# A change to a kernel

A Trainium2 kernel in raw Bass. Each change is traced through the code before it is run; then its result is given, and at the end why.

## The inputs

From the reference program:

~~~python
kernel_name = 'mk_prb_d1_jaxref_r8_335738'
_drawn_inputs = setup_inputs
def setup_inputs(seed: int=0):
    np.random.seed(seed)
    _w = jnp.asarray
    def _L0_attn_setup():
        import jax, jax.numpy as jnp
        import numpy as np
        B, T = (4, 256)
        D_MODEL = 128
        N_HEADS = 8
        HEAD_DIM = 32
        KV_LRANK = 64
        def _orthogonalize_per_head(w):
            chunks = w.reshape(N_HEADS, HEAD_DIM, D_MODEL)
            def ns(m):
                A = m @ m.T
                Bm = 1.5 * jnp.eye(HEAD_DIM, dtype=m.dtype) - 0.5 * A
                return Bm @ m
            return jax.vmap(ns)(chunks).reshape(w.shape)
        key = jax.random.key(seed)
        ks = jax.random.split(key, 6)
        def lin(k, out_dim, in_dim):
            bound = 1.0 / np.sqrt(in_dim)
            return jax.random.uniform(k, (out_dim, in_dim), jnp.float32, -bound, bound)
        Wq = _orthogonalize_per_head(lin(ks[0], N_HEADS * HEAD_DIM, D_MODEL))
        return {'x': jax.random.normal(ks[1], (B, T, D_MODEL), jnp.float32), 'Wq': Wq, 'Wkv_down': lin(ks[2], KV_LRANK, D_MODEL), 'Wk_up': lin(ks[3], N_HEADS * HEAD_DIM, KV_LRANK), 'Wv_up': lin(ks[4], N_HEADS * HEAD_DIM, KV_LRANK), 'Wo': lin(ks[5], D_MODEL, N_HEADS * HEAD_DIM)}
    _L0_attn_in = _L0_attn_setup()
    def _L0_ffn_setup():
        import jax, jax.numpy as jnp
        import numpy as np
        B, T, D, F, E = (4, 256, 128, 512, 8)
        key = jax.random.key(seed)
        k = jax.random.split(key, 7)
        x = jax.random.normal(k[0], (B, T, D), dtype=jnp.float32)
        wr = jax.random.normal(k[1], (D,), dtype=jnp.float32)
        br = jnp.zeros((), dtype=jnp.float32)
        W1 = jax.random.normal(k[2], (E, D, F), dtype=jnp.float32) * 0.02
        b1 = jnp.zeros((E, F), dtype=jnp.float32)
        W2 = jax.random.normal(k[3], (E, F, D), dtype=jnp.float32) * 0.02
        b2 = jnp.zeros((E, D), dtype=jnp.float32)
        return {'x': x, 'wr': wr, 'br': br, 'W1': W1, 'b1': b1, 'W2': W2, 'b2': b2}
    _L0_ffn_in = _L0_ffn_setup()
    _d = {'L0_attn_x': _L0_attn_in['x'], 'L0_attn_Wq': _L0_attn_in['Wq'], 'L0_attn_Wkv_down': _L0_attn_in['Wkv_down'], 'L0_attn_Wk_up': _L0_attn_in['Wk_up'], 'L0_attn_Wv_up': _L0_attn_in['Wv_up'], 'L0_attn_Wo': _L0_attn_in['Wo'], 'L0_ffn_wr': _L0_ffn_in['wr'], 'L0_ffn_br': _L0_ffn_in['br'], 'L0_ffn_W1': _L0_ffn_in['W1'], 'L0_ffn_b1': _L0_ffn_in['b1'], 'L0_ffn_W2': _L0_ffn_in['W2'], 'L0_ffn_b2': _L0_ffn_in['b2']}
    _x0 = _d['L0_attn_x']
    _d['L0_attn_x'] = jax.random.normal(jax.random.fold_in(jax.random.key(seed), 1), (32, 256, 128), dtype=_x0.dtype)
    del _x0
    return _d
def setup_inputs(seed=0):
    import zlib
    import numpy as np
    out = dict(_drawn_inputs(seed))
    spreads = {'L0_ffn_b1': (0.0, 0.8), 'L0_ffn_b2': (0.0, 0.8)}
    factors = {'L0_attn_Wq': 7.008,
     'L0_attn_Wkv_down': 4.32,
     'L0_attn_Wk_up': 6.992,
     'L0_attn_Wv_up': 4.04,
     'L0_attn_Wo': 4.083,
     'L0_ffn_wr': 6.754,
     'L0_ffn_W1': 8.0,
     'L0_ffn_W2': 8.0}
    for name, (base, spread) in spreads.items():
        noise = np.random.default_rng([zlib.crc32(name.encode()), seed]).standard_normal(out[name].shape)
        drawn = base * np.exp(spread * noise) if base else spread * noise
        out[name] = jnp.asarray(drawn.astype(out[name].dtype))
    for name, factor in factors.items():
        out[name] = (out[name] * factor).astype(out[name].dtype)
    return out
~~~

## The kernel

This version passes the check below. Parts that the changes do not touch are left out, as marked.

~~~python
from contextlib import ExitStack
import concourse.bass as bass
from concourse import mybir
P = 128
F32 = mybir.dt.float32
F16 = mybir.dt.float16
I32 = mybir.dt.int32
ALU = mybir.AluOpType
ACT = mybir.ActivationFunctionType
AX = mybir.AxisListType
WS = 16.0
EPS = 1e-5
def attention_moe_block(nc, x, wqT, wkvd, wkupT, wvupT, woT, wr, br, W1, b1T, W2, b2, out):
    B, T, D = x.shape
    HD = 32
    NH = wqT.shape[1] // HD
    R = wkvd.shape[0]
    E, _, F = W1.shape
    NTOK = B * T
    NC = NTOK // P
    SB = 4 * P
    NSB = NTOK // SB
    HG = 4
    NG = NH // HG
    NU = NSB * NG
# ... lines 26 to 36 stand in the diff
    SCALE = float(HD) ** -0.5
    assert T == 2 * P and D == P and SB == 2 * T and FC * P == F and R == 64
# ... lines 39 to 45 stand in the diff
        def sb(name, shape, dt):
            return ctx.enter_context(nc.sbuf_tensor(name, shape, dt))
        def sem(name):
            return ctx.enter_context(nc.semaphore(name))
# ... lines 50 to 55 left out
        stk = sb("stk", [P, 4, 2, HG, SB], F16)
# ... lines 57 to 59 left out
        vt = sb("vt", [P, 2, 4, NH * HD], F32)
# ... lines 61 to 73 left out
        sel = sb("sel", [P, E, P], F16)
        b1c = sb("b1c", [P, E * FC], F32)
        route = sb("route", [P, 184], F32)
# ... lines 77 to 89 stand in the diff
        wr_f, br_f = prob_f[:, 2176:2177], prob_f[:, 2304:2305]
        wr_i, wr_c, wr_d = prob_f[:, 2180:2181].bitcast(I32), prob_f[:, 2181:2182], prob_f[:, 2182:2183]
        b2_f = prob_f[:, 2432:2432 + D]
        stats = padd_f[:, 0:NC * 6].rearrange("p (c s) -> p c s", s=6)
        lnb = padd_f[:, 384:384 + NC * 6].rearrange("p (s c) -> p s c", c=NC)
        ones16 = padd_f[0:16, 768:768 + SB // 2].bitcast(F16)
# ... lines 96 to 106 stand in the diff
        n_e, nt_e, off_e, iota_e = (route[:, 96 + 8 * i:104 + 8 * i] for i in range(4))
        nt_i = route[:, 128:136].bitcast(I32)
# ... lines 109 to 114 stand in the diff
        h32 = xTl[:, 0:2048].bitcast(F32).rearrange("p (a n) -> p a n", a=2)
# ... lines 116 to 127 left out
        sp_small = sem("sp_small")
# ... lines 129 to 143 stand in the diff
        pe_fold = sem("pe_fold")
        dve_ws = sem("dve_ws")
        dve_stat = sem("dve_stat")
        dve_stat2 = sem("dve_stat2")
        dve_var = sem("dve_var")
        dve_ln = sem("dve_ln")
# ... lines 150 to 159 left out
        dve_rt = sem("dve_rt")
# ... lines 161 to 166 left out
        dve_ql = sem("dve_ql")
        dve_kl = sem("dve_kl")
        act_v = sem("act_v")
        sp_stk = [sem(f"sp_stk{i}") for i in range(4)]
        sp_ones = sem("sp_ones")
# ... lines 172 to 186 left out
        pool_scat = [sem(f"pool_scat{i}") for i in range(2)]
# ... lines 188 to 193 left out
        dve_fTl = sem("dve_fTl")
        pe_h = sem("pe_h")
        act_h32 = sem("act_h32")
# ... lines 197 to 199 left out
        dve_y = sem("dve_y")
# ... lines 201 to 216 left out
        def _(sp):
# ... lines 218 to 230 left out
                sp.dma_start(dst, src).then_inc(sp_small, 16)
# ... lines 232 to 241 stand in the diff
                    sp.wait_ge(dve_lw, e - EARLY - 1)
                sp.dma_start(lraw[i][:, 0:F], W1[e]).then_inc(sp_lw[i], 16)
                sp.dma_start(lraw[i][:, F:2 * F].rearrange("p (c d) -> p c d", c=FC),
                             W2[e].rearrange("(c p) d -> p c d", p=P)).then_inc(sp_lw[i], 16)
            def store_late(e):
                i = e % 2
                sp.wait_ge(dve_lw, e - EARLY + 1)
# ... lines 249 to 260 stand in the diff
            def load_stack(v, k):
                def part(row, side, src):
# ... lines 263 to 274 left out
            def store_out(s, chunk, row):
                sp.wait_ge(dve_out, s + 1)
                sp.dma_start(out_rows[bass.ds(row, SB), :].rearrange("(b p i) d -> p b i d", p=P, i=2),
                             acc[:, bass.ds(chunk, 4), :].rearrange("p (b i) d -> p b i d", i=2)).then_inc(sp_out, 16)
            def load_w2(e):
                g = 4 + e // 2
                sp.wait_ge(pool_scat[g % 2], 128 * (g // 2 + 1))
                if e >= EARLY:
# ... lines 283 to 298 stand in the diff
                    load_w2(first + 1)
# ... lines 300 to 324 left out
            def load_group(g):
                sp.dma_start(xs[:, 4 * (g % 2):4 * (g % 2) + 4, :],
# ... lines 327 to 333 stand in the diff
                if t >= NB:
                    sp.wait_ge(act_h32, t - NB + 1)
                sp.dma_start(w1_f[:, t % NB, :], wsplit[bass.ds(e, 1), :, 0:W1E // 2].squeeze(0)).then_inc(sp_w1[t % NB], 16)
            def first_weights():
# ... lines 338 to 344 stand in the diff
                sp.wait_ge(pe_fT, NB - 3)
                load_group(2)
# ... lines 347 to 353 stand in the diff
                        sp.wait_ge(pe_fT, t - 2)
                        load_group((t + 2) // 4)
# ... lines 356 to 383 stand in the diff
                body(it, 0, False, False)
# ... lines 385 to 396 left out
        def _(pool):
            c = [0]
            def step(ins):
                c[0] += 1
                ins.then_inc(pool_const, 1)
                pool.wait_ge(pool_const, c[0])
# ... lines 403 to 410 left out
            step(nc.gpsimd.affine_select(out=earlier, in_=earlier, compare_op=ALU.is_gt, fill=-1.0,
                                         base=0, pattern=[[1, P]], channel_multiplier=-1))
            step(nc.gpsimd.iota(iota_ei, pattern=[[1, E]], base=0, channel_multiplier=0))
# ... lines 414 to 430 stand in the diff
                step(nc.gpsimd.tensor_copy(wr_c, wr_i))
# ... lines 432 to 436 left out
            norm(0)
# ... lines 438 to 459 stand in the diff
                    pool.wait_ge(pool_scat[g % 2], 128 * (g // 2))
                nc.gpsimd.indirect_dma_start(
                    out=xsort, out_offset=bass.IndirectOffsetOnAxis(ap=pos[:, j:j + 1], axis=0),
                    in_=xn_all[:, j, :], in_offset=None).then_inc(pool_scat[g % 2], 16)
            def gather(s, i):
# ... lines 465 to 467 left out
                nc.gpsimd.indirect_dma_start(
                    out=yg[:, s % 2, i, :], out_offset=None, in_=ysort,
                    in_offset=bass.IndirectOffsetOnAxis(ap=pos[:, j:j + 1], axis=0)
                ).then_inc(pool_g[s % 2], 16)
# ... lines 472 to 478 stand in the diff
                        pool.wait_ge(sp_st[par], 16 * NT // 8)
                done = 0
                for n in range(8):
                    bb, h = n // 4, n % 4
                    if u < NU - 2 and n in (1, 3, 5, 6)[:3 + u // (NU // 2)]:
# ... lines 484 to 486 left out
# ... lines 487 to 492 stand in the diff
                        if j < NC:
# ... lines 494 to 497 left out
        def _(act):
# ... lines 499 to 502 left out
            def norm(s):
                for ch in (4 * s, 4 * s + 1):
                    ins = nc.scalar.activation(xn_all[:, ch, :], acc[:, ch, :], ACT.Identity,
                                               scale=lnb[:, 3, ch:ch + 1], bias=lnb[:, 4, ch:ch + 1])
                ins.then_inc(act_xn, 1)
            def evac(s):
# ... lines 509 to 520 stand in the diff
                    j = (k + 2) % 4
                    act.wait_ge(sp_stk[j], (v - 2 - j) * 24 + 96)
                nc.scalar.activation(split[:, k % 2, 1, :], bank[b], ACT.Copy,
                                     scale=1.0 / WS).then_inc(act_qh, 1)
            def k_high(v, k, b=7):
# ... lines 526 to 529 left out
                nc.scalar.activation(split[:, k % 2, 2, :], bank[b], ACT.Copy,
# ... lines 531 to 537 stand in the diff
                if not isinstance(v, int) or v >= 4:
                    act.wait_ge(pe_pv, v * 2 - 4 - 2 * (k % 2))
                nc.scalar.activation(vt[:, (k // 2) % 2, 2 * (k % 2):2 * (k % 2) + 2, :].rearrange("p a c -> p (a c)"),
                                     bank[6], ACT.Copy, scale=1.0 / WS).then_inc(act_v, 1)
# ... lines 542 to 557 left out
            def max_T(w, b=4):
# ... lines 559 to 561 left out
                nc.scalar.activation(mT[0:16, :], bank[b][:, 0:64].bitcast(F16)[0:16, :],
                                     ACT.Copy).then_inc(act_mT, 1)
            def late_weights(e):
# ... lines 565 to 578 stand in the diff
                    if qk:
# ... lines 580 to 589 left out
# ... lines 590 to 597 stand in the diff
# ... lines 598 to 610 left out
            act.wait_ge(dve_ln, 1)
            norm(0)
            norm(1)
            norm(2)
# ... lines 615 to 624 stand in the diff
                    cast(b1c[:], b1c[:], WS)
                    cast(b2s[0:E, :], b2_f[0:E, :], WS)
                    cast(b2s[32:32 + E, :], b2_f[32:32 + E, :], WS)
# ... lines 628 to 633 stand in the diff
                    root(2)
# ... lines 635 to 637 left out
                if s == 5:
# ... lines 639 to 660 stand in the diff
                body(it, False, False)
# ... lines 662 to 665 left out
# ... lines 666 to 671 stand in the diff
            V.memset(b2s[:], 0.0).then_inc(dve_set, 1)
            c = [0]
            def step(ins):
                c[0] += 1
                ins.then_inc(dve_keys, 1)
                dve.wait_ge(dve_keys, c[0])
            def statistics(s):
                if s < 4:
                    dve.wait_ge(sp_x0[s], 16)
                else:
                    dve.wait_ge(sp_x[s // 4], 16)
                for ch in range(4 * s, 4 * s + 4):
                    V.bn_stats(stats[:, ch:ch + 1, :], acc[:, ch:ch + 1, :]).then_inc(dve_stat, 1)
            def variance(q):
                ch = slice(q * NC // 4, (q + 1) * NC // 4)
                dve.wait_ge(dve_stat, (q + 1) * NC // 4)
                me, m2e, mo, m2o = (stats[:, ch, i] for i in (1, 2, 4, 5))
                V.tensor_tensor(lnb[:, 5, ch], me, mo, ALU.add).then_inc(dve_stat2, 1)
                V.tensor_tensor(lnb[:, 2, ch], m2e, m2o, ALU.add).then_inc(dve_stat2, 1)
                step(V.tensor_tensor(lnb[:, 0, ch], me, mo, ALU.subtract))
                step(V.tensor_tensor(lnb[:, 1, ch], lnb[:, 0, ch], lnb[:, 0, ch], ALU.mult))
                step(V.tensor_scalar(lnb[:, 1, ch], lnb[:, 1, ch], 0.25, EPS, ALU.mult, ALU.add))
                dve.wait_ge(dve_stat2, 2 * q + 2)
                V.tensor_scalar(lnb[:, 0, ch], lnb[:, 5, ch], 0.5, None, ALU.mult)
                V.scalar_tensor_tensor(lnb[:, 1, ch], lnb[:, 2, ch], 1.0 / D, lnb[:, 1, ch],
                                       ALU.mult, ALU.add).then_inc(dve_var, 1)
            def scale_bias(q):
# ... lines 699 to 705 stand in the diff
            def low_T(s):
                dve.wait_ge(act_xTh, s + 1)
                cols = slice(s * SB, (s + 1) * SB)
                V.tensor_tensor(xTl[:, cols], bank[2 + s % 3], xTh[:, cols], ALU.subtract).then_inc(dve_xTl, 1)
# ... lines 710 to 720 left out
            def weight_lows():
# ... lines 722 to 725 left out
                low(wk_s[:, 1, :], bank[6][:, 0:256], wk_s[:, 0, :], WS)
# ... lines 727 to 746 stand in the diff
                    V.tensor_tensor_scan(cum.rearrange("p e c -> p (e c)"), place,
                                         bank[5], 0.0, ALU.mult, ALU.add).then_inc(dve_rank, 1)
# ... lines 749 to 760 left out
                if part == 4:
# ... lines 762 to 767 stand in the diff
                if part == 6:
# ... lines 769 to 772 left out
            def tile_experts(part):
                if part == 0:
                    dve.wait_ge(pe_v, 6)
                    step(V.tensor_tensor(cmp, ct_e.unsqueeze(1).broadcast_to([P, 88, E]),
                                         iota_t.unsqueeze(2).broadcast_to([P, 88, E]), ALU.is_le))
                else:
                    step(V.reduce_sum(tsum, cmp, AX.X))
                    step(V.tensor_scalar(tsum, tsum, float(E - 1), None, ALU.min))
                    V.tensor_copy(texp[:], tsum).then_inc(dve_rt, 1)
            def row_max(w, n, k):
                dve.wait_ge(pe_s, 8 * w + n + 1)
                bb, h = n // 4, n % 4
                col = 4 * h + 2 * bb
                if n == 0 and (not isinstance(w, int) or w >= 2):
                    dve.wait_ge(pe_mT, w - 1)
                V.tensor_reduce(negm[:, k % 2, col:col + 2], bank[n % 2].rearrange("p (a c) -> p a c", a=2),
                                AX.X, ALU.max, negate=True).then_inc(dve_max, 1)
# ... lines 790 to 826 left out
            def late_low(e):
                i = e % 2
                dve.wait_ge(act_lw, e - EARLY + 1)
                V.scalar_tensor_tensor(lblk[i][:, :, 1, :], lraw[i].rearrange("p (b n) -> p b n", b=8), WS,
                                       lblk[i][:, :, 0, :], ALU.mult, ALU.subtract).then_inc(dve_lw, 1)
            def body(it, half, first, last):
                for k in range(UPI):
                    u = unit_of(it, k)
                    f = first and k == 0
# ... lines 836 to 857 stand in the diff
# ... lines 858 to 886 left out
            def y_out(t):
                dve.wait_ge(pe_y, t + 1)
                if t % 4 == 0 and t >= 8:
                    dve.wait_ge(sp_st[t // 4 % 2], t // 8 * 16)
                V.reduce_sum(ys[:, t % 8, :], bank[2 + t % 2][:, 0:2 * D].rearrange("p (a d) -> p d a", a=2), AX.X
                             ).then_inc(dve_y, 1)
# ... lines 893 to 903 left out
# ... lines 904 to 917 stand in the diff
                    scale_bias(2)
                    statistics(12)
                if s == 4:
                    k_low(1, 1)
                    q_low(1, 1)
                    statistics(13)
# ... lines 924 to 939 stand in the diff
            key_add(NU // 2 - 1, 7, 2)
            for t in range(2):
# ... lines 942 to 957 stand in the diff
# ... lines 958 to 965 left out
        def _(pe):
# ... lines 967 to 972 left out
            def proj_q(v, sbv, k, b=6):
                cols, toks = slice(k % 2 * P, (k % 2 + 1) * P), bass.ds(sbv * SB, SB)
                split_mm(bank[b], wq_s[:, 0, cols], wq_s[:, 1, cols], xTh[:, toks], xTl[:, toks]
                         ).then_inc(pe_q, 1)
            def proj_k(v, sbv, k, b=7):
                cols, toks = slice(k % 2 * P, (k % 2 + 1) * P), bass.ds(sbv * SB, SB)
                split_mm(bank[b], wk_s[:, 0, cols], wk_s[:, 1, cols], xTh[:, toks], xTl[:, toks]
                         ).then_inc(pe_k, 1)
# ... lines 981 to 1078 left out
            def body(it, half, first, last):
                for k in range(UPI):
                    u = unit_of(it, k)
                    f = first and k == 0
                    qk = not (last and k >= 1)
                    nxt = not (last and k == 3)
# ... lines 1085 to 1102 stand in the diff
                            mm(bank[5], earlier, oh.rearrange("p e c -> p (e c)"), start=True, stop=True).then_inc(pe_rank, 1)
                        if n == 2 and half == 0 and first and k == 1:
                            pe.wait_ge(dve_rank, 2)
# ... lines 1106 to 1112 stand in the diff
                                pe.wait_ge(dve_acc, it * 2 + k // 2 - 1)
# ... lines 1114 to 1160 left out
            for s in range(3, NSB):
                token_T(s)
                if s == 3:
                    pe.wait_ge(dve_ws, 4)
# ... lines 1165 to 1171 stand in the diff
                    pe.wait_ge(dve_ql, 1)
# ... lines 1173 to 1181 left out
                if s == 14:
                    pe.wait_ge(dve_kl, 3)
                    transpose_max(0, 0, 7)
# ... lines 1185 to 1199 stand in the diff
            pe.wait_ge(dve_rt, 3)
            pe.wait_ge(dve_max, 8 * (NU // 2 - 1) + LEAD + 8)
            tok_T(0)
            tok_T(1)
            values(NU - 1, 3, 1, NU // 2)
# ... lines 1205 to 1223 stand in the diff
            body(NIT - 1, 1, False, True)
# ... lines 1225 to 1261 left out
~~~

## The check

Each version is built for the chip and then run in the instruction-level simulator with its race detector on. The run must end, and the outputs must be finite and agree with the reference within bounds. A version can fail by a data race, a semaphore race, a deadlock, NaN or inf, wrong values, a read of memory that it has not written, or a refusal by the build. The simulator fills memory that was never written with NaN and refuses most reads of bytes that still belong to an earlier tile.

## Change 1, to the kernel above

~~~diff
--- before.py
+++ after.py
@@ -26,11 +26,13 @@
     UPI = 4
     NIT = NU // UPI
     LEAD = 13
-    WSTEP = (6, 8, 10, 12)
+    WSTEP = (8, 10)
     EARLY = len(WSTEP)
-    LATE = 9
+    LATE_AT = {2: 7, 3: 9, 4: 10, 5: 11, 6: 12, 7: 13}
+    LATE = {u: e for e, u in LATE_AT.items()}
     FC = F // P
     NT = NC + E
+    NTC = NT - 1
     NB = 7
     W1E = 2 * F + 8
     WE = W1E + 2 * F
@@ -39,7 +41,7 @@
     assert NT % 4 == 0 and NU % (2 * UPI) == 0
     x_rows = x.rearrange("b t d -> (b t) d")
     out_rows = out.rearrange("b t d -> (b t) d")
-    xsort = nc.dram_tensor("xsort", (NT * P, D), F32).ap()
+    xsort = nc.dram_tensor("xsort", ((NT + 1) * P, D), F32).ap()
     ysort = nc.dram_tensor("ysort", (NT * P, D), F32).ap()
     wsplit = nc.dram_tensor("wsplit", (E, P, WE // 2), F32).ap()
     with ExitStack() as ctx:
@@ -77,13 +79,13 @@
         b2s = sb("b2s", [P, D], F16)
         pos = sb("pos", [P, NC], I32)
         texp = sb("texp", [P, 88], I32)
+        zpos = sb("zpos", [P, E], I32)
         stk_f = stk[:, :, :, :, :].rearrange("p a b c d -> p (a b c d)")
         prob_f = prob[:, :, :, :, :].rearrange("p a b c d -> p (a b c d)")
         padd_f = padd[:, :, :, :].rearrange("p a b c -> p (a b c)")
         wraw = stk_f[:, 12288:16384].bitcast(F32)
-        wstage = [wraw[:, 0:1024], wraw[:, 1024:2048], prob_f[:, 0:1024], prob_f[:, 2560:3584]]
-        wout_f = [stk_f[:, 8192:10240].bitcast(F32), stk_f[:, 10240:12288].bitcast(F32),
-                  vt[:, 1, :, :].rearrange("p a c -> p (a c)")]
+        wstage = [wraw[:, 0:1024], wraw[:, 1024:2048]]
+        wout_f = [prob_f[:, 0:1024], prob_f[:, 2560:3584]]
         wblk = [w.bitcast(F16).rearrange("p (b s n) -> p b s n", b=8, s=2) for w in wout_f]
         wq_f, wkup_f, wvup_f = prob_f[:, 1024:1280], prob_f[0:R, 1280:1536], prob_f[0:R, 1536:1792]
         wkvd_f = prob_f[0:R, 1792:1920]
@@ -96,11 +98,13 @@
         keys, kf, kgt, ef = (padd_f[:, 1024 + 64 * i:1088 + 64 * i] for i in range(4))
         ki = padd_f[:, 1280:1344].bitcast(I32)
         iota_ti = padd_f[:, 1472:1560].bitcast(I32)
+        iota_pi = padd_f[:, 1560:1561].bitcast(I32)
         oT_f = oT[:, :, :, :].rearrange("p a b c -> p (a b c)")
         zero = oT_f[:, 0:1024]
         oh = oT_f[:, 1024:1280].bitcast(F16).rearrange("p (e c) -> p e c", e=E)
         earlier = oT_f[:, 1280:1344].bitcast(F16)
         onesh = oT_f[:, 1344:1408].bitcast(F16)
+        ztile = oT_f[:, 1408:1536]
         cum = oT_f[:, 1536:2048].rearrange("p (e c) -> p e c", e=E)
         place = rinv[:, :, :].rearrange("p a t -> p (a t)")
         ct_e, iota_t, tsum = route[:, 0:8], route[:, 8:96], route[:, 96:184]
@@ -109,6 +113,7 @@
         iota_ei = route[:, 136:144].bitcast(I32)
         upto = route[:, 144:144 + E + 1]
         posf = route[:, 96:160]
+        iota_p, zposf = route[:, 160:161], route[:, 161:161 + E]
         cmp = xTh[:, 0:1408].bitcast(F32).rearrange("p (t e) -> p t e", e=E)
         xs = xTh[:, 0:2048].bitcast(F32).rearrange("p (a n) -> p a n", a=8)
         ys = xTh[:, 2048:4096].bitcast(F32).rearrange("p (a n) -> p a n", a=8)
@@ -129,15 +134,18 @@
         sp_x0 = [sem(f"sp_x0_{i}") for i in range(4)]
         sp_x = [sem(f"sp_x{i}") for i in range(4)]
         sp_zero = sem("sp_zero")
-        sp_w = [sem(f"sp_w{i}") for i in range(4)]
-        sp_ws = [sem(f"sp_ws{i}") for i in range(3)]
+        sp_w = [sem(f"sp_w{i}") for i in range(2)]
+        sp_ws = [sem(f"sp_ws{i}") for i in range(2)]
         sp_wf = sem("sp_wf")
         sp_lw = [sem(f"sp_lw{i}") for i in range(2)]
         sp_ls = [sem(f"sp_ls{i}") for i in range(2)]
         act_lw = sem("act_lw")
         dve_lw = sem("dve_lw")
         pool_const = sem("pool_const")
-        pool_lo = sem("pool_lo")
+        dve_wl = sem("dve_wl")
+        pool_var = sem("pool_var")
+        dve_oh = sem("dve_oh")
+        pool_zero = sem("pool_zero")
         act_w = sem("act_w")
         act_cast = sem("act_cast")
         dve_set = sem("dve_set")
@@ -232,10 +240,11 @@
             load_x(2)
             load_x(3)
             def load_weights(e):
-                sp.dma_start(wstage[e % 4][:, 0:F], W1[e]).then_inc(sp_w[e % 4], 16)
-                sp.dma_start(wstage[e % 4][:, F:2 * F].rearrange("p (c d) -> p c d", c=FC),
-                             W2[e].rearrange("(c p) d -> p c d", p=P)).then_inc(sp_w[e % 4], 16)
-            zrows = xsort.rearrange("(p n) d -> p (n d)", p=P)
+                sp.dma_start(wstage[e][:, 0:F], W1[e]).then_inc(sp_w[e], 16)
+                sp.dma_start(wstage[e][:, F:2 * F].rearrange("p (c d) -> p c d", c=FC),
+                             W2[e].rearrange("(c p) d -> p c d", p=P)).then_inc(sp_w[e], 16)
+            def store_zeros():
+                sp.dma_start(xsort[NC * P:NT * P, :].rearrange("(p n) d -> p (n d)", p=P), zero).then_inc(sp_zero, 16)
             def load_late(e):
                 i = e % 2
                 if e >= EARLY + 2:
@@ -249,12 +258,9 @@
                 sp.dma_start(wsplit[e, :, 0:F], lout[i][:, 0:F]).then_inc(sp_ls[i], 16)
                 sp.dma_start(wsplit[e, :, W1E // 2:], lout[i][:, F:2 * F]).then_inc(sp_ls[i], 16)
             def store_weights(e):
-                sp.wait_ge(pool_lo, e + 1)
-                sp.dma_start(wsplit[e, :, 0:F], wout_f[e % 3][:, 0:F]).then_inc(sp_ws[e % 3], 16)
-                sp.dma_start(wsplit[e, :, W1E // 2:], wout_f[e % 3][:, F:2 * F]).then_inc(sp_ws[e % 3], 16)
-            def store_zeros(first, count):
-                for i in range(first, first + count):
-                    sp.dma_start(zrows[:, i * 1024:(i + 1) * 1024], zero).then_inc(sp_zero, 16)
+                sp.wait_ge(dve_wl, e + 1)
+                sp.dma_start(wsplit[e, :, 0:F], wout_f[e][:, 0:F]).then_inc(sp_ws[e], 16)
+                sp.dma_start(wsplit[e, :, W1E // 2:], wout_f[e][:, F:2 * F]).then_inc(sp_ws[e], 16)
             def load_max(w, k):
                 sp.wait_ge(act_mT, w + 1)
                 sp.dma_start(stk[96:97, k % 4, 1, :, :], mT[0:16, :]).then_inc(sp_mrow, 16)
@@ -283,16 +289,15 @@
                     sp.wait_ge(sp_ls[e % 2], 32 * ((e - EARLY) // 2 + 1))
                 sp.dma_start(wf32[:, e * F:(e + 1) * F], wsplit[e, :, W1E // 2:]).then_inc(sp_wf, 16)
             def early_weights(u):
-                if u == LATE - 1:
+                if u == 6:
                     for par in range(2):
-                        sp.wait_ge(pool_scat[par], 128 * 2)
-                    load_late(EARLY)
-                    load_late(EARLY + 1)
-                for e in range(EARLY, E):
-                    if u == LATE + 1 + e - EARLY:
-                        store_late(e)
-                        if e + 2 < E:
-                            load_late(e + 2)
+                        sp.wait_ge(pool_scat[par], 128)
+                        load_late(EARLY + par)
+                if u - 1 in LATE:
+                    e = LATE[u - 1]
+                    store_late(e)
+                    if e + 2 < E:
+                        load_late(e + 2)
                 if u in (11, 12, 14):
                     first = {11: 0, 12: 2, 14: 4}[u]
                     load_w2(first)
@@ -327,7 +332,7 @@
                              xsort[4 * P * g:4 * P * (g + 1), :].rearrange("(c p) d -> p c d", p=P)
                              ).then_inc(sp_ld[g % 2], 16)
             def store_group(g):
-                sp.wait_ge(dve_y, 4 * g + 4)
+                sp.wait_ge(dve_y, min(4 * g + 4, NTC))
                 sp.dma_start(ysort[4 * P * g:4 * P * (g + 1), :].rearrange("(c p) d -> p c d", p=P),
                              ys[:, 4 * (g % 2):4 * (g % 2) + 4, :]).then_inc(sp_st[g % 2], 16)
             def load_w1(t, e):
@@ -338,7 +343,7 @@
                 sp.wait_ge(dve_rt, 3)
                 ex.extend(experts_of(0, 8, mybir.EngineType.SP))
                 for i in range(2):
-                    sp.wait_ge(sp_ls[i], 64)
+                    sp.wait_ge(sp_ls[i], 32 * ((E - EARLY) // 2))
                 for t in range(NB):
                     load_w1(t, ex[t])
             def experts():
@@ -347,7 +352,8 @@
                 for t in range(NB, NT):
                     if t % 8 == 0:
                         ex.extend(experts_of(t, 8, mybir.EngineType.SP))
-                    load_w1(t, ex[t])
+                    if t < NTC:
+                        load_w1(t, ex[t])
                     if t % 4 == 0 and t >= 12:
                         store_group(t // 4 - 3)
                     if t % 4 == 2 and t < NT - 2:
@@ -356,28 +362,23 @@
                 for g in range(NT // 4 - 3, NT // 4):
                     store_group(g)
             ex = []
-            for e in range(4):
+            for e in range(EARLY):
                 load_weights(e)
             load_stack(0, 0)
             sp.wait_ge(dve_set, 1)
-            store_zeros(0, 2)
+            store_zeros()
             load_stack(1, 1)
             sp.wait_ge(act_cast, 2)
             sp.dma_start(wsplit[:, :, F:W1E // 2].rearrange("e p c -> p e c"),
                          b1c[:].rearrange("p (e c) -> p e c", e=E)).then_inc(sp_b1, 16)
-            store_zeros(2, 2)
-            for e in range(EARLY):
-                store_weights(e)
-                if e < 3:
-                    store_zeros(4 + e, 1)
-            for i in range(3):
-                sp.wait_ge(sp_ws[i], 32 * len(range(i, EARLY, 3)))
+            load_stack(2, 2)
             sp.wait_ge(pool_const, 8)
             for j in range(4):
+                if j == 3:
+                    for e in range(EARLY):
+                        store_weights(e)
                 sp.dma_start(stk[96:97, j, 0, :, :], ones16[4 * j:4 * j + 4, :]).then_inc(sp_ones, 16)
-            load_stack(2, 2)
             load_max(0, 0)
-            store_zeros(7, 2)
             sp.wait_ge(sp_b1, 16)
             body(0, 0, True, False)
             for it in range(1, NIT // 2):
@@ -414,17 +415,27 @@
             step(nc.gpsimd.iota(iota_ti, pattern=[[1, 88]], base=-2, channel_multiplier=0))
             step(nc.gpsimd.tensor_copy(iota_e, iota_ei))
             step(nc.gpsimd.tensor_copy(iota_t, iota_ti))
+            step(nc.gpsimd.iota(iota_pi, pattern=[[1, 1]], base=0, channel_multiplier=1))
+            step(nc.gpsimd.tensor_copy(iota_p, iota_pi))
             def norm(s):
                 pool.wait_ge(dve_ln, s // 4 + 1)
                 for ch in (4 * s + 2, 4 * s + 3):
                     ins = nc.gpsimd.tensor_scalar(xn_all[:, ch, :], acc[:, ch, :], lnb[:, 3, ch:ch + 1],
                                                   lnb[:, 4, ch:ch + 1], ALU.mult, ALU.add)
                 ins.then_inc(pool_xn, 1)
-            def weights_low(e):
-                pool.wait_ge(act_w, e + 1)
-                nc.gpsimd.tensor_tensor(
-                    wblk[e % 3][:, :, 1, :], wstage[e % 4].rearrange("p (b n) -> p b n", b=8),
-                    wblk[e % 3][:, :, 0, :], ALU.subtract).then_inc(pool_lo, 1)
+            def variance(q):
+                ch = slice(q * NC // 4, (q + 1) * NC // 4)
+                pool.wait_ge(dve_stat, (q + 1) * NC // 4)
+                me, m2e, mo, m2o = (stats[:, ch, i] for i in (1, 2, 4, 5))
+                TT, TS = nc.gpsimd.tensor_tensor, nc.gpsimd.tensor_scalar
+                step(TT(lnb[:, 0, ch], me, mo, ALU.subtract))
+                step(TT(lnb[:, 1, ch], lnb[:, 0, ch], lnb[:, 0, ch], ALU.mult))
+                step(TT(lnb[:, 5, ch], me, mo, ALU.add))
+                step(TT(lnb[:, 2, ch], m2e, m2o, ALU.add))
+                step(TS(lnb[:, 1, ch], lnb[:, 1, ch], 0.25, EPS, ALU.mult, ALU.add))
+                step(TS(lnb[:, 2, ch], lnb[:, 2, ch], 1.0 / D, None, ALU.mult))
+                step(TS(lnb[:, 0, ch], lnb[:, 5, ch], 0.5, None, ALU.mult))
+                TT(lnb[:, 1, ch], lnb[:, 2, ch], lnb[:, 1, ch], ALU.add).then_inc(pool_var, 1)
             def router_weights():
                 pool.wait_ge(sp_small, 16 * 10)
                 step(nc.gpsimd.tensor_copy(wr_i, wr_f))
@@ -438,22 +449,28 @@
             norm(1)
             norm(2)
             router_weights()
-            for s in range(1, NSB):
-                if s + 2 < NSB:
-                    norm(s + 2)
-                if s in WSTEP:
-                    weights_low(WSTEP.index(s))
-            step(nc.gpsimd.memset(sel[:], 0.0))
-            for base in (0, -32):
-                step(nc.gpsimd.affine_select(out=sel[:], in_=sel[:], compare_op=ALU.not_equal, fill=WS,
-                                             base=base, pattern=[[-1, E], [0, P]], channel_multiplier=1))
+            for s in range(3, NSB):
+                if s in (8, 12):
+                    variance(s // 4)
+                norm(s)
+            def expert_rows():
+                step(nc.gpsimd.memset(sel[:], 0.0))
+                for base in (0, -32):
+                    step(nc.gpsimd.affine_select(out=sel[:], in_=sel[:], compare_op=ALU.not_equal, fill=WS,
+                                                 base=base, pattern=[[-1, E], [0, P]], channel_multiplier=1))
+            def scatter_zeros(e):
+                nc.gpsimd.indirect_dma_start(
+                    out=xsort, out_offset=bass.IndirectOffsetOnAxis(ap=zpos[:, e:e + 1], axis=0),
+                    in_=ztile, in_offset=None).then_inc(pool_zero, 16)
             def hidden_low(t, k):
                 pool.wait_ge(dve_hh, t + 1)
                 nc.gpsimd.tensor_tensor(hl[:, k, :], h32[:, k % 2, :], hh[:, k, :], ALU.subtract).then_inc(pool_hl, 1)
             def hidden_lows():
-                with pool.Fori(0, NT // 4) as it:
+                with pool.Fori(0, NTC // 4) as it:
                     for k in range(4):
                         hidden_low(it * 4 + k, k)
+                for t in range(NTC // 4 * 4, NTC):
+                    hidden_low(t, t % 4)
             def scatter(i):
                 g, j = i // 8, (i + NC // 2) % NC
                 if i % 8 == 0 and g >= 2:
@@ -472,7 +489,7 @@
             for u in range(NU):
                 if u == 2:
                     pool.wait_ge(dve_rt, 2)
-                    pool.wait_ge(sp_zero, 16 * 9)
+                    pool.wait_ge(pool_zero, 16 * E)
                 if u == NU // 2:
                     hidden_lows()
                     for par in range(2):
@@ -487,6 +504,14 @@
                         hs = slice(h - n % 2, h + 1)
                         nc.gpsimd.tensor_tensor(padd[:, bb, hs], prob[:, bb, hs, 0, :], prob[:, bb, hs, 1, :],
                                                 ALU.add).then_inc(pool_add, 1)
+                    if u == 0 and n == 6:
+                        expert_rows()
+                    if u == 1 and n % 2 == 1:
+                        if n == 1:
+                            pool.wait_ge(dve_rt, 1)
+                            pool.wait_ge(sp_zero, 16)
+                        for e in range(n - 1, n + 1):
+                            scatter_zeros(e)
                     if n in (0, 1, 3, 5, 7) and 2 <= u < NU // 2:
                         j = 5 * (u - 2) + done
                         done += 1
@@ -509,12 +534,9 @@
                 act.wait_ge(pe_xT, s + 1)
                 nc.scalar.activation(xTh[:, s * SB:(s + 1) * SB], bank[2 + s % 3], ACT.Copy).then_inc(act_xTh, 1)
             def expert_weights(e):
-                act.wait_ge(sp_w[e % 4], 32 * (e // 4 + 1))
-                if e >= 3:
-                    act.wait_ge(sp_ws[e % 3], 32 * (e // 3))
-                nc.scalar.activation(wblk[e % 3][:, :, 0, :], wstage[e % 4].rearrange("p (b n) -> p b n", b=8),
-                                     ACT.Copy, scale=WS)
-                nc.scalar.activation(wstage[e % 4], wstage[e % 4], ACT.Copy, scale=WS).then_inc(act_w, 1)
+                act.wait_ge(sp_w[e], 32)
+                nc.scalar.activation(wblk[e][:, :, 0, :], wstage[e].rearrange("p (b n) -> p b n", b=8),
+                                     ACT.Copy, scale=WS).then_inc(act_w, 1)
             def q_high(v, k, b=6):
                 act.wait_ge(pe_q, v + 1)
                 if not isinstance(v, int) or v >= 2:
@@ -531,7 +553,10 @@
                                      scale=1.0 / WS).then_inc(act_kh, 1)
             def root(q):
                 cols = slice(q * NC // 4, (q + 1) * NC // 4)
-                act.wait_ge(dve_var, q + 1)
+                if q < 2:
+                    act.wait_ge(dve_var, q + 1)
+                else:
+                    act.wait_ge(pool_var, q - 1)
                 nc.scalar.activation(lnb[:, 2, cols], lnb[:, 1, cols], ACT.Sqrt).then_inc(act_sd, 1)
             def v_copy(v, k):
                 act.wait_ge(pe_v, v + 1)
@@ -565,14 +590,16 @@
                 i = e % 2
                 act.wait_ge(sp_lw[i], 32 * ((e - EARLY) // 2 + 1))
                 if e >= EARLY + 2:
-                    act.wait_ge(sp_ls[i], 32)
+                    act.wait_ge(sp_ls[i], 32 * ((e - EARLY) // 2))
+                else:
+                    act.wait_ge(pool_scat[i], 128 * 2)
                 nc.scalar.activation(lblk[i][:, :, 0, :], lraw[i].rearrange("p (b n) -> p b n", b=8),
                                      ACT.Copy, scale=WS).then_inc(act_lw, 1)
             def body(it, first, last):
                 for k in range(UPI):
                     u = unit_of(it, k)
                     f = first and k == 0
-                    late = isinstance(u, int) and LATE <= u < LATE + E - EARLY
+                    late = LATE.get(u) if isinstance(u, int) else None
                     qk = not (last and k >= 1)
                     nxt = not (last and k == 3)
                     exp(u, 0, f)
@@ -590,8 +617,8 @@
                     exp(u, 4, f)
                     if not f:
                         recip(u * 2 - 1, 1)
-                    if late:
-                        late_weights(EARLY + u - LATE)
+                    if late is not None:
+                        late_weights(late)
                     exp(u, 5, f)
                     exp(u, 6, f)
                     if nxt:
@@ -615,10 +642,7 @@
             root(1)
             for s in range(NSB):
                 evac(s)
-                if s + 3 < NSB:
-                    act.wait_ge(dve_ln, (s + 3) // 4 + 1)
-                    norm(s + 3)
-                if s == 1:
+                if s == 0:
                     act.wait_ge(sp_small, 16 * 10)
                     act.wait_ge(dve_set, 1)
                     cast(wq_s[:, 0, :], wq_f, WS)
@@ -628,6 +652,9 @@
                     act.wait_ge(pe_fold, 1)
                     cast(wk_s[:, 0, :], bank[6][:, 0:256], WS)
                     cast(wv_s[:, 0, :], bank[6][:, 256:512], WS)
+                if s + 3 < NSB:
+                    act.wait_ge(dve_ln, (s + 3) // 4 + 1)
+                    norm(s + 3)
                 if s == 3:
                     k_high(0, 0)
                     q_high(0, 0)
@@ -639,22 +666,22 @@
                     v_copy(0, 0)
                 if s == 6:
                     k_high(2, 2)
-                    root(3)
                 if s == 7:
                     q_high(2, 2)
-                if s == 15:
+                    root(3)
+                    nc.scalar.preload_act_table_set("natural_log_exp_and_others")
+                if s == 14:
                     max_T(0, 7)
                 if s in WSTEP:
                     expert_weights(WSTEP.index(s))
-            nc.scalar.preload_act_table_set("natural_log_exp_and_others")
-            act.wait_ge(pool_lo, EARLY)
-            act.wait_ge(sp_ws[2], 32 * len(range(2, EARLY, 3)))
+            for e in range(EARLY):
+                act.wait_ge(sp_ws[e], 32)
             body(0, True, False)
             for it in range(1, NIT // 2):
                 body(it, False, False)
             for bb in range(2):
                 recip(NU - 2 + bb, bb)
-            for t in range(NT):
+            for t in range(NTC):
                 hidden_out(t)
             body(NIT // 2, True, False)
             with act.Fori(NIT // 2 + 1, NIT - 1) as it:
@@ -666,6 +693,7 @@
         def _(dve):
             V = nc.vector
             V.memset(zero, 0.0)
+            V.memset(ztile, 0.0)
             V.memset(upto[:, 0:1], 0.0)
             V.memset(negm[:], 0.0)
             V.memset(place, 1.0)
@@ -699,7 +727,10 @@
                 ch = slice(q * NC // 4, (q + 1) * NC // 4)
                 dve.wait_ge(act_sd, q + 1)
                 step(V.reciprocal(lnb[:, 3, ch], lnb[:, 2, ch]))
-                dve.wait_ge(dve_var, q + 1)
+                if q < 2:
+                    dve.wait_ge(dve_var, q + 1)
+                else:
+                    dve.wait_ge(pool_var, q - 1)
                 V.scalar_tensor_tensor(lnb[:, 4, ch], lnb[:, 0, ch], -1.0, lnb[:, 3, ch],
                                        ALU.mult, ALU.mult).then_inc(dve_ln, 1)
                 dve.wait_ge(dve_ln, q + 1)
@@ -727,20 +758,24 @@
                 low(wv_s[:, 1, :], bank[6][:, 256:512], wv_s[:, 0, :], WS)
             def expert_ids(part):
                 if part == 0:
-                    dve.wait_ge(pool_const, 13)
                     dve.wait_ge(pe_key, NSB)
                     step(V.reduce_sum(keys, bank[5][:, 0:6 * NC].rearrange("p (c s) -> p c s", s=6), AX.X))
                     step(V.tensor_scalar(keys, keys, 1.0 / WS, br_f, ALU.mult, ALU.add))
                     step(V.tensor_copy(ki, keys))
+                if part == 1:
                     step(V.tensor_copy(kf, ki))
                     step(V.tensor_tensor(kgt, kf, keys, ALU.is_gt))
-                else:
                     step(V.tensor_tensor(kf, kf, kgt, ALU.subtract))
+                if part == 2:
                     step(V.tensor_copy(ki, kf))
                     step(V.tensor_scalar(ki, ki, E - 1, None, ALU.bitwise_and))
                     step(V.tensor_copy(ef, ki))
                     V.tensor_tensor(oh, ef.unsqueeze(1).broadcast_to([P, E, NC]),
-                                    iota_e.unsqueeze(2).broadcast_to([P, E, NC]), ALU.is_equal).then_inc(dve_rt, 1)
+                                    iota_e.unsqueeze(2).broadcast_to([P, E, NC]), ALU.is_equal).then_inc(dve_oh, 1)
+            def weights_low(e):
+                dve.wait_ge(act_w, e + 1)
+                V.scalar_tensor_tensor(wblk[e][:, :, 1, :], wstage[e].rearrange("p (b n) -> p b n", b=8), WS,
+                                       wblk[e][:, :, 0, :], ALU.mult, ALU.subtract).then_inc(dve_wl, 1)
             def ranks(part):
                 if part == 0:
                     dve.wait_ge(pe_rank, 1)
@@ -762,6 +797,8 @@
                     step(V.tensor_tensor_scan(ct_e, ones[:, 0:E], nt_e, 0.0, ALU.mult, ALU.add))
                     step(V.tensor_tensor(off_e, ct_e, nt_e, ALU.subtract))
                     step(V.scalar_tensor_tensor(off_e, off_e, float(P), upto[:, 0:E], ALU.mult, ALU.subtract))
+                    step(V.scalar_tensor_tensor(zposf, off_e, iota_p, upto[:, 1:E + 1], ALU.add, ALU.add))
+                    V.tensor_copy(zpos[:], zposf).then_inc(dve_rt, 1)
                 if part == 5:
                     dve.wait_ge(dve_rank, 2)
                     step(V.tensor_tensor(cum, cum, off_e.unsqueeze(2).broadcast_to([P, E, NC]), ALU.add))
@@ -836,22 +873,21 @@
                     qk = not (last and k >= 1)
                     for n in range(8):
                         w, wn = (n + LEAD) // 8, (n + LEAD) % 8
-                        if not (last and k + w > 3):
+                        if not (last and k + w > 3) and not (f and half == 1 and n < 2):
                             row_max(u + w, wn, k + w)
-                        if f and half == 0:
-                            if n < 2:
-                                expert_ids(n)
-                            if n >= 4 and n < 7:
-                                ranks(n - 4)
-                        if first and half == 0 and k == 1 and 1 <= n < 6:
-                            ranks(n + 2)
+                        if f and half == 0 and n >= 4:
+                            ranks((0, 1, 3, 2)[n - 4])
+                        if first and half == 0 and k == 1 and n in (0, 1, 4, 6):
+                            ranks({0: 4, 1: 5, 4: 6, 6: 7}[n])
                         if half == 0 and isinstance(u, int):
-                            if LATE <= u < LATE + E - EARLY and n == 6:
-                                late_low(EARLY + u - LATE)
-                            if u in (7, 8) and n == 6:
-                                tile_experts(u - 7)
+                            if u in LATE and n == 6:
+                                late_low(LATE[u])
+                            if u in (6, 8) and n == 6:
+                                tile_experts(u // 2 - 3)
                             if u == 1 and n == 2:
-                                dve.wait_ge(sp_zero, 16 * 9)
+                                dve.wait_ge(sp_zero, 16)
+                            if u == 3 and n == 2:
+                                dve.wait_ge(pool_zero, 16 * E)
                         if n == 0 and not f and not (last and k == 3):
                             key_add(u - 1, 7, 2 - half)
                         if last and k >= 2 and n > 0:
@@ -904,14 +940,10 @@
             for s in range(NSB):
                 low_T(s)
                 if s == 0:
-                    statistics(8)
-                    statistics(9)
-                if s == 1:
                     weight_lows()
-                    statistics(10)
-                if s == 2:
-                    statistics(11)
-                    variance(2)
+                if s in (1, 2):
+                    statistics(2 * s + 6)
+                    statistics(2 * s + 7)
                 if s == 3:
                     k_low(0, 0)
                     q_low(0, 0)
@@ -924,16 +956,21 @@
                 if s == 5:
                     statistics(14)
                     statistics(15)
-                    variance(3)
                 if 6 <= s < 14:
                     row_max(0, s - 6, 0)
+                if s >= 14:
+                    row_max(1, s - 14, 1)
                 if s == 6:
                     k_low(2, 2)
                 if s == 7:
                     q_low(2, 2)
+                if s == 8:
                     scale_bias(3)
-            for n in range(LEAD - 8):
+                if s in WSTEP:
+                    weights_low(WSTEP.index(s))
+            for n in range(2, LEAD - 8):
                 row_max(1, n, 1)
+                expert_ids(n - 2)
             body(0, 0, True, False)
             for it in range(1, NIT // 2):
                 body(it, 0, False, False)
@@ -942,16 +979,17 @@
                 tok_high(t)
                 tok_low(t)
             finish_unit(NU // 2 - 1)
-            for t in range(NT):
-                if t + 2 < NT:
+            for t in range(NTC):
+                if t + 2 < NTC:
                     tok_high(t + 2)
                 hid_high(t)
-                if t + 2 < NT:
+                if t + 2 < NTC:
                     tok_low(t + 2)
                 if t >= 2:
                     y_out(t - 2)
-            y_out(NT - 2)
-            y_out(NT - 1)
+            for i in range(2):
+                row_max(NU // 2 + 1, LEAD - 8 + i, NU // 2 + 1)
+                y_out(NTC - 2 + i)
             body(NIT // 2, 1, True, False)
             with dve.Fori(NIT // 2 + 1, NIT - 1) as it:
                 body(it, 1, False, False)
@@ -1085,18 +1123,19 @@
                     sbu = it * 2 + k // 2
                     kdone = u + 4 if qk else (it + 1) * UPI
                     for n in range(8):
-                        if n == 0 and qk:
+                        seam = f and half == 1
+                        if n == 0 and qk and not seam:
                             pe.wait_ge(act_v, u + 1)
                             if f:
                                 pe.wait_ge(dve_ql, u + 3)
                             proj_q(u + 3, it * 2 + (k + 3) // 2, k + 3)
                         w, wn = (n + LEAD) // 8, (n + LEAD) % 8
-                        if not (last and k + w > 3):
+                        if not (last and k + w > 3) and not (seam and n < 2):
                             scores(u + w, wn, k + w, it + (k + w) // 4)
                         if not (f and half == 0 and n < 2):
                             scores_T(u, n, k)
                         if f and half == 0 and n == 3:
-                            pe.wait_ge(dve_rt, 1)
+                            pe.wait_ge(dve_oh, 1)
                             mm(bank[5], onesh, oh.rearrange("p e c -> p (e c)"), start=True, stop=True).then_inc(pe_rank, 1)
                         if f and half == 0 and n == 5:
                             pe.wait_ge(dve_rank, 1)
@@ -1106,7 +1145,7 @@
                         if n == 2 and not f:
                             values(u * 2 - 1, k + 3, 1, it * 2 + (k + 1) // 2 * 2)
                             sums(u - 1, 1, last and k == 3, half)
-                        if n == 1 and qk:
+                        if n == 1 and qk and not seam:
                             if f:
                                 pe.wait_ge(dve_kl, u + 3)
                             elif half == 1 or not first:
@@ -1165,7 +1204,7 @@
                     pe.wait_ge(dve_xTl, 1)
                     proj_k(0, 0, 0)
                     proj_q(0, 0, 0)
-                    pe.wait_ge(pool_const, 19)
+                    pe.wait_ge(pool_const, 21)
                 if s == 4:
                     pe.wait_ge(dve_kl, 1)
                     proj_k(1, 0, 1)
@@ -1185,15 +1224,15 @@
                 token_keys(s - 3)
                 if 5 <= s < 13:
                     scores(0, s - 5, 0, 0)
+                if s >= 13:
+                    scores(1, s - 13, 1, 0)
             for s in range(NSB - 3, NSB):
                 token_keys(s)
-            for n in range(2):
+            for n in range(3, LEAD - 8):
                 scores(1, n, 1, 0)
             pe.wait_ge(sp_ones, 64)
             for n in range(2):
                 scores_T(0, n, 0)
-            for n in range(2, LEAD - 8):
-                scores(1, n, 1, 0)
             body(0, 0, True, False)
             with pe.Fori(1, NIT // 2) as it:
                 body(it, 0, False, False)
@@ -1205,19 +1244,31 @@
             sums(NU // 2 - 1, 1, False, 0)
             hidden(0)
             ex = []
-            for t in range(NT):
+            for t in range(NTC):
                 ex += experts_of(t, 1, mybir.EngineType.PE)
-                if t + 2 < NT:
+                if t + 2 < NTC:
                     tok_T(t + 2)
-                if t + 1 < NT:
+                if t + 1 < NTC:
                     hidden(t + 1)
                 if t == 2:
                     pe.wait_ge(sp_wf, 16 * E)
                 if t >= 2:
                     output(t - 2, ex[t - 2])
-            output(NT - 2, ex[NT - 2])
-            output(NT - 1, ex[NT - 1])
-            pe.wait_ge(dve_y, NT)
+            u = NU // 2
+            pe.wait_ge(act_v, u + 1)
+            pe.wait_ge(dve_ql, u + 3)
+            pe.wait_ge(act_h32, NTC - 2)
+            proj_q(u + 3, (u + 3) // 2, u + 3)
+            pe.wait_ge(dve_fTl, NTC - 1)
+            scores(u + 1, LEAD - 8, u + 1, (u + 1) // 4)
+            output(NTC - 2, ex[NTC - 2])
+            pe.wait_ge(dve_fTl, NTC)
+            scores(u + 1, LEAD - 7, u + 1, (u + 1) // 4)
+            output(NTC - 1, ex[NTC - 1])
+            pe.wait_ge(dve_kl, u + 3)
+            pe.wait_ge(act_h32, NTC - 1)
+            proj_k(u + 3, (u + 3) // 2, u + 3)
+            pe.wait_ge(dve_y, NTC)
             body(NIT // 2, 1, True, False)
             with pe.Fori(NIT // 2 + 1, NIT - 1) as it:
                 body(it, 1, False, False)
~~~

### Trace

1. Inventory, in diff order.
- Constants: two early experts at s=8,10; LATE maps units 7,9,10,11,12,13 to experts 2..7; NTC=71; xsort gains a tile.
- Buffers: zpos, ztile, iota_p, zposf; wstage is stk slot 3, wout is prob_f[0:1024] and [2560:3584].
- Semaphores: sp_w and sp_ws shrink to two; dve_wl, pool_var, dve_oh and pool_zero are new.
- SP: one zero store, late loads from u=6, store_group limit, reordered prologue without its sp_ws waits.
- Pool: variance(2), variance(3), sel built in u=0, zero scatters in u=1, hidden_lows over 71.
- ACT: early casts, root waits, table preload, 71 tiles.
- DVE: key work in three parts, weights_low, rank order, ztile wait, two seam maxima.
- PE: scores(1) earlier; seam projections and scores before the second-half body.

2. Sizes. B=32, T=256 give NTOK=8192, NC=64, NSB=16, NU=32, NT=72, NIT=8. Can 72 tiles be needed? The expert counts sum to 64*128, so total padding is a multiple of 128 below 8*128, at most 7 tiles. The maximum is 71, so NTC covers all data. `xsort[NC * P:NT * P, :]` has 1024*128 elements, 1024 per partition, which is exactly `zero`.

3. Zero scatter. off_e becomes 128*tile_start - upto[e]; adding iota_p and upto[e+1] gives 128*tile_start + n_e + p. These rows begin at the first unused row and run for 128. The last can reach row 72*128-1 at most for 71 tiles, inside 73 tiles. Indices are unique within each DMA. A spill into the next expert's rows is overwritten only after `pool.wait_ge(pool_zero, 16 * E)`, all eight completions. Router keys are spread over many integers before the mask, so counts are near 1024 and adjacent zero ranges do not meet. The tail store is ordered by `pool.wait_ge(sp_zero, 16)`.

4. Producers of the new names. iota_p is Pool step 14, iota_e earlier; PE waits pool_const 21 before the keys, and DVE waits pe_key 16, so they reach DVE through PE. zpos is copied from zposf after a step and raises dve_rt to 1; pos then makes 2 and texp 3, matching Pool and SP waits. oh has its own dve_oh. route columns 160..168 miss posf 96:160 and upto 144:153; tsum covers them only at u=8, after use.

5. ztile at oT_f[1408:1536]: overwritten while the scatters read? Pool issues them in u=1, DVE waits pool_zero 128 at u=3 n=2. The oT writer is left out. The sp_zero wait at u=1 n=2 protects columns 0:1024, and 512-column units put the third unit at 1024:1536, two units later, which agrees with the new wait.

6. Early weights. Experts 0 and 1 load into stk slot 3. ACT writes each high half, then `weights_low` waits act_w and computes 16*w-high. Pool formerly subtracted from a scaled copy, so values agree. SP stores only after dve_wl, and the slot-3 ones row is written after both store waits. ACT waits sp_ws[0] and [1] for 32 before exp writes prob. The removed SP sp_ws waits: later SP loads follow load_max's act_mT waits, behind ACT's sp_ws waits. Closed transitively.

7. Late weights. SP u=6 waits 128 on each pool_scat parity, so scatters 0..15 have landed. ACT waits 256 on parity 0 for expert 2 and on parity 1 for expert 3 before writing lblk. Those cover groups 2 and 3. Pool issues five per unit: scatter 23 at u=6, scatter 31 at u=8, before ACT's u=7 and u=9. The lraw/lblk addresses are left out. Expert 4 waits sp_ls[0] 32, expert 6 waits 64; load_late(4) waits dve_lw 1. SP stores at 8,10,11,12,13,14. Three experts per parity give 96, the value first_weights uses.

8. Variance on Pool. Could it deadlock? Pool finishes norm(3..7), needing only dve_ln 2, then waits dve_stat 48; DVE reaches that at s=2. ACT root(2) waits pool_var 1 at s=3; DVE scale_bias(2) follows, so Pool norm(8) proceeds. For q=3, dve_stat 64 arrives at s=5, root(3) at s=7, scale_bias(3) at s=8, ACT norm(12) at s=9. weights_low(0) comes after scale_bias(3) on DVE, while ACT does expert 0 before norm(12). Dependent Pool operations pass through step, and the final add's inputs were all waited. Moving casts before norm(3) needs PE's fold before token_T(3); that fold is in left-out prologue lines, and s=3 already expects dve_ws 4.

9. Prologue scores. PE issues scores(1,0..2) at s=13..15 and n=3,4 after. Index 10 reuses the bank of index 8, whose maximum DVE takes at s=14. Expert_ids starts after row_max(1,2), and keys finish before PE issues scores(1,3). keys in padd are overwritten at Pool n=5; that needs exp 5, and PE issues scores_T(5) only after its dve_oh wait at n=3. No cycle.

10. Rank order 0,1,3,2. Part 2 moves to n=7 after pe_rank 2, and PE waits dve_rank 2 only at u=1 n=2. Part 3's body is left out, so its independence from cum cannot be shown. The final recip calls suggest rinv is first written in the next unit. ef and oh are made earlier.

11. Expert phase. Pool runs 17*4 loop tiles and 68,69,70. SP loads groups 0..17, skips W1 for tile 71; store_group(17) waits dve_y 71. Its stale eighth slot was written before and is never gathered. sp_st reaches 144 per parity.

12. Seam. scores(17,5) uses bank 1 after dve_fTl 70, scores(17,6) bank 0 after 71: that suits tok_T(69), tok_T(70) in alternating banks. DVE takes row_max(17,5), y_out(69), row_max(17,6), y_out(70), the order in which PE issues them. proj_q writes bank 6 after act_h32 69, covering tile 68; proj_k writes bank 7 after 70, covering tile 69. If hidden(70) used either bank, this would collide. Its bank is in left-out lines; the staggered counts fit a rotation with tile 70 elsewhere, but do not prove it. The body omits precisely the two projections, two scores and two maxima moved.

13. Weighing. No printed line gives a certain fault. The riskiest new access is proj_q into bank 6 while ACT may still read tile 70, with ztile and the rank swap next. The counts elsewhere are consistent, so the forecast is a pass, with a data race as the main alternative.

Verdict before the run: it passes the check (chance of passing: 66 in 100).

### Result

The version passed the check. It also gave the right result on a Trainium2 chip.

## Why change 1 passed

A near version failed with a data race:

~~~text
RaceCondition: Single-core race (core 0)
WRITE(stk) without proper synchronization with prior op READ(stk) which is DVE instruction #115, but this WRITE is only synchronized with DVE instructions through #110. The current op is SDMA packets on HWDGE queue of SP (qSPDynamicHW) engines 0,1,2,3 (#44 on engine 0).
[cut]
~~~

From that version to this one:

~~~diff
--- before.py
+++ after.py
@@ -375,7 +375,8 @@
             sp.wait_ge(pool_const, 8)
             for j in range(4):
+                if j == 3:
+                    for e in range(EARLY):
+                        store_weights(e)
                 sp.dma_start(stk[96:97, j, 0, :, :], ones16[4 * j:4 * j + 4, :]).then_inc(sp_ones, 16)
-            for e in range(EARLY):
-                store_weights(e)
             load_max(0, 0)
             sp.wait_ge(sp_b1, 16)
~~~

The easiest place to break is the prologue store of the ones rows. `wraw = stk_f[:, 12288:16384].bitcast(F32)` puts both `wstage` buffers in slot 3 of `stk`, on all partitions. DVE's `weights_low(e)` reads `wstage[e]` and then increments `dve_wl`. The `j == 3` DMA writes `stk[96:97, 3, 0, :, :]`, four of the sixteen rows of 256 fp32 words in `ones16`, which fall inside `wstage[0]`.

In the passing version `store_weights(e)` runs first at `j == 3`, and its `sp.wait_ge(dve_wl, e + 1)` holds SP until DVE has finished reading `wstage[0]` and `wstage[1]`. ACT's reads are covered too, because DVE waits `act_w` before its own.

The near version issued all four row DMAs and only then called `store_weights`. The message fits: a write to `stk` by the SP queue on engines 0 to 3, against a read by DVE instruction #115, with DVE known only through #110. It names no line; that #115 is a `weights_low` read is likely, since the moved store is the sole difference. The rule is from the code: a DMA that reuses bytes which another engine's compute read needs a wait that covers the last such read.

The trace in hindsight. Step 6 decided it: "the slot-3 ones row is written after both store waits". The near version's race is the absence of exactly that order.

One clause of step 6 is only partly shown by the printed code: "ACT waits sp_ws[0] and [1] for 32 before exp writes prob". The waits are printed and stand before `body(0, True, False)`, but the body of `exp` is left out, so that it writes `prob` is inferred.

The pass settles, in the simulator and for a right result on the chip, the doubts of steps 10 and 12. Steps 5, 7, 8, 9, 10 and 12 rested on left-out lines. Step 13 ranked `proj_q` into bank 6 as the riskiest access and left slot 3 unnamed.

To carry over. When staging buffers are aliased onto slots that a later DMA fills, find for each such DMA the wait that follows the last compute read of those bytes, and check that it stands before the DMA on the issuing queue.
